# A change to a kernel

A Trainium2 kernel in raw Bass. Each change is traced through the code before it is run; then its result is given, and at the end why.

## The inputs

From the reference program:

~~~python
kernel_name = 'mk_perceiver_d1_seqx_r4_1b18ce'
~~~

The reference program's inputs, by name, type and shape:

~~~text
x: float32 [16, 64, 256]
ctx_1024: float32 [16, 1601, 256]
L0_xattn_Wq: float32 [256, 256]
L0_xattn_bq: float32 [256]
L0_xattn_Wk: float32 [256, 256]
L0_xattn_bk: float32 [256]
L0_xattn_Wv: float32 [256, 256]
L0_xattn_bv: float32 [256]
L0_xattn_Wo: float32 [256, 256]
L0_xattn_bo: float32 [256]
L0_attn_W_in: float32 [1160, 256]
L0_attn_W_conv: float32 [512, 1, 4]
L0_attn_b_conv: float32 [512]
L0_attn_A_log: float32 [8, 64, 64]
L0_attn_D: float32 [8, 64]
L0_attn_dt_bias: float32 [8]
L0_attn_norm_w: float32 [512]
L0_attn_W_out: float32 [256, 512]
L0_ffn_Ws1: float32 [256, 1024]
L0_ffn_bs1: float32 [1024]
L0_ffn_Ws2: float32 [512, 256]
L0_ffn_bs2: float32 [256]
L0_ffn_We1: float32 [12, 256, 1536]
L0_ffn_be1: float32 [12, 1536]
L0_ffn_We2: float32 [12, 768, 256]
L0_ffn_be2: float32 [12, 256]
L0_ffn_Wr: float32 [256, 12]
L0_ffn_br: float32 [12]
~~~

## The kernel

This version passes the check below. Parts that the changes do not touch are left out, as marked.

~~~python
from contextlib import ExitStack
import numpy as np
import concourse.bass as bass
from concourse import mybir
F32 = mybir.dt.float32
F32R = mybir.dt.float32r
BF16 = mybir.dt.bfloat16
U32 = mybir.dt.uint32
ALU = mybir.AluOpType
ACT = mybir.ActivationFunctionType
AX_X = mybir.AxisListType.X
P = 128
NB, L, D = 16, 64, 256
TOK = NB * L
TT = TOK // P
KD = D // P
LN_EPS = 1e-5
S = 1601
H, DH = 16, 16
ROWS = [P] * (S // P) + [S % P]
NT = len(ROWS)
HC = P // DH
HQ = 4
KW = 267
KCH = [(s0, min(KW, S - s0)) for s0 in range(0, S, KW)]
S_FIRST = len(KCH) // 2 * KW
# ... lines 27 to 29 left out
SUM_LAG = 2
LAG = 3
DI, NS, NH, HD = 512, 64, 8, 64
XC = DI // P
# ... lines 34 to 37 left out
E, HR, HS = 12, 768, 512
TAU = 1.5
RTILES = (2 * TOK + E * (P - 1)) // P
BUFS = 3
class Chain:
    def __init__(self, eng, sem):
        self.eng, self.sem, self.n = eng, sem, 0
    def did(self, ins):
        self.n += 1
        ins.then_inc(self.sem, 1)
        return self.n
    def wait(self):
        self.eng.wait_ge(self.sem, self.n)
# ... lines 51 to 57 stand in the diff
        chain = ctx.enter_context(nc.semaphore("l_chain"))
        block = ctx.enter_context(nc.Block())
# ... lines 60 to 65 stand in the diff
            c = Chain(pool, made)
            c.link(pool.memset(sb["ident"][:, :], 0.0))
            c.link(pool.memset(sb["hmask"][:, :], 1.0))
            c.link(pool.memset(sb["minus_half"][:, :], -0.5))
            c.link(pool.memset(sb["zeros"][:, :], 0.0))
            c.link(pool.affine_select(out=sb["ident"][:, :], in_=sb["ident"][:, :], compare_op=ALU.not_equal,
                                     fill=1.0, base=0, pattern=[[-1, P]], channel_multiplier=1))
            c.link(pool.affine_select(out=sb["hmask"][:, :], in_=sb["hmask"][:, :], compare_op=ALU.is_ge,
                                      fill=0.0, base=0, pattern=[[-DH, HC]], channel_multiplier=1))
            c.link(pool.affine_select(out=sb["hmask"][:, :], in_=sb["hmask"][:, :], compare_op=ALU.is_ge,
                                      fill=0.0, base=DH - 1, pattern=[[DH, HC]], channel_multiplier=-1))
        @block.vector
        def _(dve):
            dve.wait_ge(made, 7)
            for i in range(HQ):
                for c in range(KD):
                    ins = nc.vector.tensor_reduce(sb["qmask"][:, c * HQ + i:c * HQ + i + 1], sb["hmask"][:, i::HQ],
                                                  AX_X, ALU.add)
            ins.then_inc(chain, 1)
def layer_norm(nc, sb, tag, xln=None):
    with ExitStack() as ctx:
# ... lines 87 to 90 left out
        if xln is None:
            xln = ctx.enter_context(nc.sbuf_tensor(f"{tag}_xln", [P, TT, D], F32))
        ps = ctx.enter_context(nc.psum_tensor(f"{tag}_ps", [P, 4, 512], F32))
        chain = ctx.enter_context(nc.semaphore(f"{tag}_chain"))
        var_ready = ctx.enter_context(nc.semaphore(f"{tag}_var_ready"))
        rstd_ready = ctx.enter_context(nc.semaphore(f"{tag}_rstd_ready"))
        xln_ready = ctx.enter_context(nc.semaphore(f"{tag}_xln_ready"))
        turned = ctx.enter_context(nc.semaphore(f"{tag}_turned"))
        copied = ctx.enter_context(nc.semaphore(f"{tag}_copied"))
        block = ctx.enter_context(nc.Block())
        @block.vector
        def _(dve):
            c = Chain(dve, chain)
            for t in range(TT):
                c.did(nc.vector.bn_stats(stats[:, t, :], sb["x"][:, t, :]))
            c.wait()
            for t in range(TT):
                c.did(nc.vector.bn_aggr(mv[:, t, :], stats[:, t, :]))
            c.wait()
            nc.vector.tensor_scalar(vare[:, :], mv[:, :, 1], LN_EPS, None, ALU.add).then_inc(var_ready, 1)
            dve.wait_ge(rstd_ready, 1)
            for t in range(TT):
                nc.vector.tensor_scalar(xln[:, t, :], sb["x"][:, t, :], mv[:, t, 0:1], rstd[:, t:t + 1],
                                        ALU.subtract, ALU.mult).then_inc(xln_ready, 1)
        @block.gpsimd
        def _(pool):
            pool.wait_ge(var_ready, 1)
            pool.tensor_tensor(rstd[:, :], vare[:, :], sb["minus_half"][:, :], ALU.pow).then_inc(rstd_ready, 1)
        @block.tensor
        def _(pe):
            for t in range(TT):
                pe.wait_ge(xln_ready, t + 1)
                if t >= 4:
                    pe.wait_ge(copied, t - 3)
                for c in range(KD):
                    ins = nc.tensor.transpose(ps[:, t % 4, c * P:(c + 1) * P], xln[:, t, c * P:(c + 1) * P],
                                              sb["ident"][:, :])
                ins.then_inc(turned, 1)
        @block.scalar
        def _(act):
            for t in range(TT):
                act.wait_ge(turned, t + 1)
                nc.scalar.copy(sb["xlnT"][:, :, t * P:(t + 1) * P],
                               ps[:, t % 4, 0:KD * P].rearrange("p (c s) -> p c s", c=KD)).then_inc(copied, 1)
def load_ssm(sp, d, m, loaded):
    w = d["w_inT"].rearrange("(c p) n -> p c n", p=P)
    bcol, ccol = 2 * DI, 2 * DI + NS
    for dst, src in ((m["wx"][:, :, :], w[:, :, DI:2 * DI]), (m["wz"][:, :, :], w[:, :, 0:DI]),
                     (m["wb"][:, :, 0:NS], w[:, :, bcol:bcol + NS]), (m["wb"][:, :, NS:P], w[:, :, bcol:bcol + NS]),
                     (m["wc"][:, :, 0:NS], w[:, :, ccol:ccol + NS]), (m["wc"][:, :, NS:P], w[:, :, ccol:ccol + NS]),
                     (m["wdt"][:, :, :], w[:, :, ccol + NS:ccol + NS + NH]),
                     (m["convw"][:, :, :], d["w_conv"]), (m["convb"][:, :], d["b_conv"]),
                     (m["dtb"][:, :], d["dt_bias"].rearrange("(h a) -> h a", a=1)), (m["A"][:, :], d["a_log"]),
                     (m["dskip"][:, :], d["dskip"]), (m["nw"][:, :], d["norm_w"]),
# ... lines 145 to 150 stand in the diff
    c.link(pool.memset(m["seldt"][:, :, :], 0.0))
    c.link(pool.memset(m["fold"][:, :, :], 0.0))
    c.link(pool.memset(m["ones"][:, :], 1.0))
    for i in range(3):
        v = m["sel"][32 * i:32 * i + 32, :, :, :]
        c.link(pool.affine_select(out=v, in_=v, compare_op=ALU.not_equal, fill=1.0, base=0,
                                  pattern=[[-2, 16], [-1, 2], [0, NS]], channel_multiplier=1))
    flat = m["fold"][:, :, :].rearrange("p j k -> p (j k)")
    for e in range(2):
        c.link(pool.memset(flat[NS * e:NS * (e + 1), e::34], 1.0))
# ... lines 161 to 175 stand in the diff
        made = ctx.enter_context(nc.semaphore("q_made"))
        block = ctx.enter_context(nc.Block())
# ... lines 178 to 196 stand in the diff
            for m in range(KD):
                for n in range(2):
                    for k in range(KD):
                        ins = nc.tensor.matmul(ps[:, 2 * m + n, :], wq[:, k, m * P:(m + 1) * P],
                                               sb["xlnT"][:, k, n * 512:(n + 1) * 512],
                                               start=(k == 0), stop=(k == KD - 1))
                    ins.then_inc(done, 1)
        @block.scalar
        def _(act):
            act.wait_ge(loaded, 32)
            nc.scalar.mul(bqs[:, :], bq[:, :], DH ** -0.5).then_inc(scaled, 1)
            act.wait_ge(scaled, 1)
            for j in range(2 * KD):
                m, n = j // 2, j % 2
                act.wait_ge(done, j + 1)
                nc.scalar.activation(q[:, m, n * 512:(n + 1) * 512], ps[:, j, :], ACT.Identity,
                                     bias=bqs[:, m:m + 1], scale=DH ** -0.5).then_inc(scaled, 1)
                act.wait_ge(scaled, j + 2)
                nc.scalar.copy(a["qTh"][:, m, n * 512:(n + 1) * 512], q[:, m, n * 512:(n + 1) * 512])\
                    .then_inc(high, 1)
        @block.vector
        def _(dve):
            for j in range(2 * KD):
                m, n = j // 2, j % 2
                dve.wait_ge(high, j + 1)
                part = a["qTh"][:, m, n * 512:(n + 1) * 512].bitcast(F32)
                nc.vector.tensor_tensor(a["qTl"][:, m, n * 512:(n + 1) * 512], q[:, m, n * 512:(n + 1) * 512],
                                        part, ALU.subtract)
def attention(nc, d, sb, a):
    with ExitStack() as ctx:
        def sbuf(name, shape, dt=F32):
# ... lines 228 to 234 stand in the diff
        mx = sbuf("mx", [P, SLOTS, H])
        vb = sbuf("vb", [P, SLOTS, D])
        half = sbuf("half", [P, H, L // 2])
# ... lines 238 to 240 left out
        vn = sbuf("vn", [P, SLOTS, D])
        otmp = sbuf("otmp", [P, KD, HQ, L])
        ps_s = [ctx.enter_context(nc.psum_tensor(f"ps_s{i}", [P, 2, 512], F32)) for i in range(2)]
# ... lines 244 to 250 stand in the diff
        kT_ready = sem("kT_ready")
        v_product = sem("v_product")
        vb_ready = sem("vb_ready")
# ... lines 254 to 266 left out
        block = ctx.enter_context(nc.Block())
# ... lines 268 to 277 left out
        def is_first(n):
            return isinstance(n, int) and n == 0
        def is_last(n):
            return isinstance(n, int) and n == NB - 1
        def before(t, par, back):
            i = (NT * par + t - back) % (2 * NT)
            return ROWS[i % NT], SLOT[i], i % 2
# ... lines 285 to 295 stand in the diff
            def spread_part(n, par, j):
                c, part = j // 2, j % 2
                src = (a["qTh"], a["qTl"])[part]
                pool.tensor_tensor(
                    qbd[par][part][:, c, :, :],
                    src[:, c, bass.ds(n * L, L)].bitcast(F32).unsqueeze(1).broadcast_to([P, HC, L]),
                    sb["hmask"][:, :].unsqueeze(2).broadcast_to([P, HC, L]), ALU.mult).then_inc(qbd_ready, 1)
            def scale_values(g, par, t):
                rows, slot, i = before(t, par, SUM_LAG)
# ... lines 305 to 312 left out
            def batch(n, par):
# ... lines 314 to 316 left out
                for t in range(NT):
                    g = n * NT + t
                    rows, slot, i = before(t, par, 0)
# ... lines 320 to 324 left out
                    pool.tensor_tensor(half[0:rows, :, :], prob[0:rows, slot, :, 0:L // 2],
                                       prob[0:rows, slot, :, L // 2:L], ALU.add).then_inc(half_ready, 1)
# ... lines 327 to 329 left out
                    pool.tensor_tensor(quarter[0:rows, i, :, :], half[0:rows, :, 0:L // 4],
                                       half[0:rows, :, L // 4:L // 2], ALU.add).then_inc(quarter_ready, 1)
# ... lines 332 to 338 left out
        def _(act):
            def keys(n, par, j):
                m, (s0, w) = j % KD, KCH[j // KD]
                act.wait_ge(k_product, n * NK + j + 1)
                nc.scalar.activation(kT[par][0][:, m, s0:s0 + w], ps_k[j % 2][:, 0:w], ACT.Identity,
                                     bias=a["bk"][:, m:m + 1]).then_inc(kh_ready, 1)
            def batch(n, par):
# ... lines 346 to 348 left out
                for t in range(NT):
                    g = n * NT + t
                    rows, slot, _ = before(t, par, 0)
                    if t >= NT - NK and not is_last(n):
                        keys(n + 1, 1 - par, t - NT + NK)
# ... lines 354 to 359 stand in the diff
            def keys(n, par, j):
                m, (s0, w) = j % KD, KCH[j // KD]
                if j % (NK // 2) == 0:
                    pe.wait_ge(ctx_loaded[par][j // (NK // 2)], (n - par) * 8 + 16)
                if not (is_first(n) and j < 2):
                    pe.wait_ge(kT_ready, n * NK + j - 1)
                for k in range(KD):
                    ins = nc.tensor.matmul(ps_k[j % 2][:, 0:w], a["wk"][:, k, m * P:(m + 1) * P],
                                           ctxT[par][:, k, s0:s0 + w], start=(k == 0), stop=(k == KD - 1))
                ins.then_inc(k_product, 1)
            def values_product(g, n, par, t, back):
                rows, slot, i = before(t, par, back)
# ... lines 372 to 383 left out
            def batch(n, par):
# ... lines 385 to 387 left out
                for t in range(NT):
                    g = n * NT + t
                    rows, slot, i = before(t, par, 0)
                    s0 = t * P
# ... lines 392 to 396 left out
                    ins.then_inc(v_product, 1)
# ... lines 398 to 408 left out
                    if t >= NT - NK and not is_last(n):
                        keys(n + 1, 1 - par, t - NT + NK)
                    if not (isinstance(g, int) and g < LAG):
                        values_product(g - LAG, n - 1 if t < LAG else n, par, t, LAG)
# ... lines 413 to 418 stand in the diff
            def sum_tile(g, par, t):
                rows, slot, i = before(t, par, SUM_LAG)
                dve.wait_ge(quarter_ready, g + 1)
                if not (isinstance(g, int) and g < 2):
                    dve.wait_ge(rz_ready, g - 1)
                nc.vector.tensor_reduce(z[0:rows, i, :], quarter[0:rows, i, :, :], AX_X, ALU.add)\
                    .then_inc(z_ready, 1)
            def invert_tile(g, par, t):
                rows, slot, i = before(t, par, SUM_LAG)
# ... lines 428 to 430 left out
                nc.vector.reciprocal(rz[0:rows, i, :], z[0:rows, i, :]).then_inc(rz_ready, 1)
            def take_output(n):
                o = ps_o[:, :].rearrange("p (c i l) -> p (c i) l", c=KD, i=HQ)
                dve.wait_ge(pv_done, n * NT + NT)
                if not is_first(n):
                    dve.wait_ge(o_read, n)
                nc.vector.tensor_tensor(
                    otmp[:, :, :, :].rearrange("p c i l -> p (c i) l"), o,
                    sb["qmask"][:, :].unsqueeze(2).broadcast_to([P, KD * HQ, L]), ALU.mult).then_inc(o_masked, 1)
# ... lines 440 to 444 left out
            def low_keys(n, par, j):
                m, (s0, w) = j % KD, KCH[j // KD]
                dve.wait_ge(kh_ready, n * NK + j + 1)
                nc.vector.scalar_tensor_tensor(out=kT[par][1][:, m, s0:s0 + w], in0=ps_k[j % 2][:, 0:w],
                                               scalar=a["bk"][:, m:m + 1],
                                               in1=kT[par][0][:, m, s0:s0 + w].bitcast(F32),
                                               op0=ALU.add, op1=ALU.subtract).then_inc(kT_ready, 1)
            def batch(n, par):
# ... lines 453 to 455 left out
                for t in range(NT):
                    g = n * NT + t
                    rows, slot, i = before(t, par, 0)
                    early = isinstance(g, int) and g < 4
                    summed = not (isinstance(g, int) and g < SUM_LAG)
                    if summed:
                        sum_tile(g - SUM_LAG, par, t)
                    dve.wait_ge(v_product, g + 1)
                    if not early:
                        dve.wait_ge(vn_ready, g - 3)
                    nc.vector.tensor_tensor(vb[0:rows, slot, :], ps_v[0:rows, 0:D], a["bv"][0:rows, :], ALU.add)\
# ... lines 467 to 471 left out
                    nc.vector.tensor_reduce(mx[0:rows, slot, :], scores, AX_X, ALU.max).then_inc(max_ready, 1)
# ... lines 473 to 475 left out
                    nc.vector.tensor_tensor(prob[0:rows, slot, :, :], scores,
                                            mx[0:rows, slot, :].unsqueeze(2).broadcast_to([rows, H, L]),
                                            ALU.subtract).then_inc(sub_ready, 1)
# ... lines 479 to 484 left out
            def tail():
                for k in range(SUM_LAG):
                    g = NB * NT - SUM_LAG + k
                    sum_tile(g, 0, k)
# ... lines 489 to 494 stand in the diff
        ps = ctx.enter_context(nc.psum_tensor("op_ps", [P, TT, 512], F32))
        biased = ctx.enter_context(nc.semaphore("op_biased"))
        done = ctx.enter_context(nc.semaphore("op_done"))
        block = ctx.enter_context(nc.Block())
        @block.tensor
        def _(pe):
            for t in range(TT):
                for c in range(KD):
                    ins = nc.tensor.matmul(ps[:, t, 0:D], a["oT"][:, c, t * P:(t + 1) * P], a["wo"][:, c, :],
                                           start=(c == 0), stop=(c == KD - 1))
                ins.then_inc(done, 1)
        @block.vector
        def _(dve):
            for t in range(TT):
                nc.vector.tensor_tensor(sb["x"][:, t, :], sb["x"][:, t, :], a["bo"][:, :], ALU.add).then_inc(biased, 1)
            for t in range(TT):
# ... lines 511 to 517 stand in the diff
        def sem(name):
            return ctx.enter_context(nc.semaphore(name))
# ... lines 520 to 526 stand in the diff
        bc_ready = sem("sp_bc_ready")
        z_ready = sem("sp_z_ready")
# ... lines 529 to 534 left out
        dt_ready = sem("sp_dt_ready")
        hi_ready = sem("sp_hi_ready")
# ... lines 537 to 543 stand in the diff
            kind, c = jobs[j]
            if kind == "dt":
# ... lines 546 to 552 left out
        def banks(j, rows=P):
            return ps[j % 4][0:rows, :, :].rearrange("p a s -> p (a s)")
        def source(s):
# ... lines 556 to 565 stand in the diff
                    if s == 0:
                        sp.dma_start(m["dt3"][NH * i:NH * (i + 1), :], part[i][0:NH, 0, :]).then_inc(moved[0], 16)
                        continue
# ... lines 569 to 576 stand in the diff
            for j, (kind, c) in enumerate(jobs):
                if j >= 4:
                    out_of(pe, j - 4)
                w = {"x": m["wx"][:, :, c * P:(c + 1) * P], "z": m["wz"][:, :, c * P:(c + 1) * P],
                     "b": m["wb"][:, :, :], "c": m["wc"][:, :, :], "dt": m["wdt"][:, :, :]}[kind]
                rows = NH if kind == "dt" else P
                for n in range(2):
                    for k in range(KD):
                        ins = nc.tensor.matmul(ps[j % 4][0:rows, n, :], w[:, k, :],
                                               sb["xlnT"][:, k, n * 512:(n + 1) * 512],
                                               start=(k == 0), stop=(k == KD - 1))
                ins.then_inc(product, 1)
        @block.scalar
        def _(act):
            def conv_first(c):
                act.wait_ge(product, c + 2)
                if c >= 2:
                    act.wait_ge(x_ready, c - 1)
                nc.scalar.activation(conv[:, c % 2, :, :].rearrange("p b l -> p (b l)"), banks(c + 1), ACT.Identity,
                                     bias=m["convb"][:, c:c + 1], scale=m["convw"][:, c, 3:4]).then_inc(conv_bias, 1)
# ... lines 597 to 600 left out
            def high(s):
# ... lines 602 to 605 left out
                if s >= 2:
                    act.wait_ge(moved[s % 2], 16 * sum(moves(r) for r in range(s % 2, s, 2)))
                nc.scalar.copy(part[0][0:rows_of(s), s % 2, :], source(s)).then_inc(hi_ready, 1)
            def middle(s):
                act.wait_ge(left_ready, s + 1)
                nc.scalar.copy(part[1][0:rows_of(s), s % 2, :], left[0:rows_of(s), s % 2, :]).then_inc(mid_ready, 1)
            act.wait_ge(loaded, SSM_LOADS * 16)
            nc.scalar.activation(m["A"][:, :], m["A"][:, :], ACT.Exp).then_inc(a_exp, 1)
            act.wait_ge(product, 1)
# ... lines 615 to 641 left out
        def _(dve):
# ... lines 643 to 654 left out
            def leave(s):
# ... lines 656 to 658 left out
                nc.vector.tensor_tensor(left[0:rows_of(s), s % 2, :], source(s), part[0][0:rows_of(s), s % 2, :],
                                        ALU.subtract).then_inc(left_ready, 1)
            def low(s):
                dve.wait_ge(mid_ready, s + 1)
                nc.vector.tensor_tensor(part[2][0:rows_of(s), s % 2, :], left[0:rows_of(s), s % 2, :],
                                        part[1][0:rows_of(s), s % 2, :], ALU.subtract).then_inc(lo_ready, 1)
            def keep(name, j):
                dve.wait_ge(product, j + 1)
# ... lines 667 to 670 left out
            nc.vector.scalar_tensor_tensor(out=dt_a[:, :, :], in0=dt_v[:, :, :], scalar=0.0, in1=dt_a[:, :, :],
                                           op0=ALU.max, op1=ALU.add).then_inc(dt_ready, 1)
# ... lines 673 to 685 left out
            keep("BT", XC + 1)
            low(3)
# ... lines 688 to 694 stand in the diff
        def sem(name):
            return ctx.enter_context(nc.semaphore(name))
        DECAYS, INPS, STATES, SEEN = 2, 4, 4, 4
        decay = sbuf("decay", [P, DECAYS, TOK])
        inp = sbuf("inp", [P, INPS, TOK])
        state = sbuf("state", [P, STATES, TOK])
        seen = sbuf("seen", [P, SEEN, TOK])
# ... lines 702 to 710 left out
        folded = sem("m_folded")
        y_skip = sem("m_y_skip")
        y_out = sem("m_y_out")
        block = ctx.enter_context(nc.Block())
# ... lines 715 to 727 left out
        def _(pe):
            def fold(c, k, g):
                q, j = order[k]
                pe.wait_ge(seen_ready, g + 1)
                if k == 0 and not isinstance(c, int):
                    pe.wait_ge(y_skip, c)
                for n in range(2):
                    ins = nc.tensor.matmul(ps_y[32 * q:32 * q + 32, n, :], m["fold"][:, j, :],
                                           seen[:, k % SEEN, n * 512:(n + 1) * 512],
# ... lines 737 to 742 stand in the diff
                    if k % 32 == 0:
                        if has(c, k, 1):
# ... lines 745 to 763 left out
        def _(act):
            def chunk(c):
                for k in range(UNITS):
                    q, j = order[k]
                    g = c * UNITS + k
                    if k % 32 == 0:
                        act.wait_ge(dt_ready, c * 2 + k // 32 + 1)
                    if has(c, k, DECAYS):
                        act.wait_ge(state_ready, g - DECAYS + 1)
                    nc.scalar.activation(decay[:, k % DECAYS, :], flat(ps_dt), ACT.Exp,
                                         scale=m["A"][:, bass.ds(c * UNITS + 16 * q + j, 1)]).then_inc(decay_ready, 1)
            chunks(act, chunk)
        @block.vector
        def _(dve):
# ... lines 778 to 784 left out
            def take_output(c):
                dve.wait_ge(folded, c * UNITS + UNITS)
                x = m["xs"][:, bass.ds(c, 1), :].rearrange("p a s -> p (a s)")
                nc.vector.scalar_tensor_tensor(out=x, in0=x, scalar=m["dskip"][:, bass.ds(c, 1)], in1=flat(ps_y),
                                               op0=ALU.mult, op1=ALU.add).then_inc(y_skip, 1)
            def gate_output(c):
# ... lines 791 to 793 left out
                nc.vector.tensor_tensor(y, x, y, ALU.mult).then_inc(y_out, 1)
# ... lines 795 to 815 left out
        def _(pool):
            def chunk(c):
                for k in range(UNITS):
                    g = c * UNITS + k
                    pool.wait_ge(state_ready, g + 1)
                    if has(c, k, SEEN):
                        pool.wait_ge(folded, g - SEEN + 1)
# ... lines 823 to 893 stand in the diff
    sp.wait_ge(cleared, 1)
    for i in range(3):
        r = 32 * i
        sp.dma_start(f["bias"][r:r + E, 0:2 * HR], d["be1"]).then_inc(f["bias_loaded"], 16)
        sp.dma_start(f["bias"][r:r + E, 2 * HR:2 * HR + D], d["be2"]).then_inc(f["bias_loaded"], 16)
        sp.dma_start(f["bias"][r + E:r + E + 1, 0:2 * HS], d["bs1"]).then_inc(f["bias_loaded"], 16)
        sp.dma_start(f["bias"][r + E:r + E + 1, 2 * HR:2 * HR + D], d["bs2"]).then_inc(f["bias_loaded"], 16)
    sp.dma_start(f["ws1"][:, :, :], d["ws1"].rearrange("(c p) n -> p c n", p=P)).then_inc(f["ws_loaded"], 16)
    sp.dma_start(f["ws2"][:, :, :], d["ws2"].rearrange("(c p) n -> p c n", p=P)).then_inc(f["ws_loaded"], 16)
def clear_biases(pool, f, cleared):
    pool.memset(f["bias"][:, :], 0.0).then_inc(cleared, 1)
def build_routing(pool, f, made):
    def iota(out, pattern, mult=0):
# ... lines 907 to 913 left out
    c.link(pool.affine_select(out=f["before"][:, :], in_=f["before"][:, :], compare_op=ALU.is_ge, fill=0.0,
                              base=-1, pattern=[[1, P]], channel_multiplier=-1))
# ... lines 916 to 919 left out
    for i in range(3):
        rows = slice(32 * i, 32 * i + 32)
# ... lines 922 to 943 stand in the diff
            return ctx.enter_context(nc.sbuf_tensor(name, shape, dt))
        def sem(name):
            return ctx.enter_context(nc.semaphore(name))
# ... lines 947 to 957 left out
        tiles = sbuf("tiles", [P, E])
# ... lines 959 to 985 left out
        chain, logits_ready = sem("e_chain"), sem("e_logits_ready")
# ... lines 987 to 999 left out
        block = ctx.enter_context(nc.Block())
# ... lines 1001 to 1025 left out
        def _(sp):
# ... lines 1027 to 1044 left out
        def _(pool):
# ... lines 1046 to 1070 left out
        def _(pe):
            def up(kind, T, turn, b, half):
                w, q = width(kind), T * 2 + half
                if kind == "shared":
                    weights, rows = f["ws1"][:, :, :], sb["xlnT"][:, :, T * P:(T + 1) * P]
                    biases, n = f["sel_shared"][:, :], 2 * HS
                else:
                    weights, rows = w1[b][:, :].rearrange("p (c n) -> p c n", c=KD), xT[b][:, :, :]
                    biases, n = sel[:, bass.ds(T - TT, 1), :].rearrange("p a s -> p (a s)"), 2 * HR
# ... lines 1080 to 1087 left out
                    nc.tensor.matmul(ps[half][:, 0:w], biases, f["biases"][:, col:col + w], start=True, stop=False)
# ... lines 1089 to 1101 left out
            def down(kind, T, turn, b, half):
                q, chunks = T * 2 + half, width(kind) // P
                if kind == "shared":
                    weights, biases = f["ws2"][:, :, :], f["sel_shared"][:, :]
                else:
                    weights = w2[b][:, :].rearrange("p (c n) -> p c n", c=HR // P)
                    biases = sel[:, bass.ds(T - TT, 1), :].rearrange("p a s -> p (a s)")
# ... lines 1109 to 1113 left out
                    nc.tensor.matmul(ps_y[:, 0:D], biases, f["biases"][:, 2 * HR:2 * HR + D], start=True, stop=False)
# ... lines 1115 to 1144 left out
                nc.tensor.matmul(ps_r, f["before"][:, :], f["taken"][:, :, :].rearrange("p t e -> p (t e)"),
                                 start=True, stop=False,
                                 skip_group_check=True)
# ... lines 1148 to 1167 left out
        def _(act):
# ... lines 1169 to 1195 left out
        def _(dve):
# ... lines 1197 to 1261 left out
            def take_y(kind, T, turn, b):
# ... lines 1263 to 1266 left out
                else:
                    if not known(turn, 1):
                        dve.wait_ge(y_stored[b], turn * 16)
                    nc.vector.tensor_copy(y[b][:, :], ps_y[:, 0:D]).then_inc(y_taken, 1)
# ... lines 1271 to 1299 left out
def perceiver_layer(nc, d):
    with ExitStack() as ctx:
        def sbuf(name, shape, dt=F32, to=ctx):
            return to.enter_context(nc.sbuf_tensor(name, shape, dt))
        sb = {"x": sbuf("x_sb", [P, TT, D]), "xlnT": sbuf("xlnT", [P, KD, TOK]), "ident": sbuf("ident", [P, P]),
# ... lines 1305 to 1312 stand in the diff
            ("wr", [P, KD, E], F32), ("br", [P, E], F32), ("experts", [P, E], F32), ("row", [P, 1], F32),
            ("part_row", [96, 1], F32), ("tile_no", [P, RTILES], F32), ("full", [P, TT], F32), ("one", [P, E], F32),
            ("before", [P, P], BF16), ("all", [P, P], BF16), ("taken", [P, TT + 1, E], BF16),
            ("sel_shared", [96, P], BF16), ("biases", [96, 2 * HR + D], BF16))})
        with ExitStack() as ssm:
            ssm_loaded = ssm.enter_context(nc.semaphore("ssm_loaded"))
            m = {n: sbuf(n, s, dt, to=ssm) for n, s, dt in (
                ("wx", [P, KD, DI], F32), ("wz", [P, KD, DI], F32), ("wb", [P, KD, P], F32), ("wc", [P, KD, P], F32),
                ("wdt", [P, KD, NH], F32), ("convw", [P, XC, 4], F32), ("convb", [P, XC], F32), ("dtb", [NH, 1], F32),
                ("A", [P, XC * UNITS], F32), ("sel", [96, 16, 2, NS], BF16), ("seldt", [3 * NH, NH, P], BF16),
# ... lines 1323 to 1332 stand in the diff
            f.update({n: sbuf(n, s, dt, to=ssm) for n, s, dt in (
                ("xln", [P, TT, D], F32), ("ws1", [P, KD, 2 * HS], F32), ("ws2", [P, HS // P, D], F32))})
            with ExitStack() as part:
# ... lines 1336 to 1344 stand in the diff
    import numpy as _np
    import concourse.bacc as _bacc
# ... lines 1347 to 1381 left out
~~~

## The check

Each version is built for the chip and then run in the instruction-level simulator with its race detector on. The run must end, and the outputs must be finite and agree with the reference within bounds. A version can fail by a data race, a semaphore race, a deadlock, NaN or inf, wrong values, a read of memory that it has not written, or a refusal by the build. The simulator fills memory that was never written with NaN and refuses most reads of bytes that still belong to an earlier tile.

## Change 1, to the kernel above

~~~diff
--- before.py
+++ after.py
@@ -51,7 +51,11 @@
     def link(self, ins):
         self.did(ins)
         self.wait()
-def load_inputs(nc, d, sb):
+def load_context(sp, d, a, n, par, h):
+    s0, s1 = ((0, S_FIRST), (S_FIRST, S))[h]
+    sp.dma_start(a["ctxT"][par][:, :, s0:s1], d["ctxT"][n].rearrange("(c p) s -> p c s", p=P)[:, :, s0:s1])\
+      .then_inc(a["ctx_loaded"][par][h], 16)
+def load_inputs(nc, d, sb, a, m, ssm_loaded, slots_cleared):
     with ExitStack() as ctx:
         loaded = ctx.enter_context(nc.semaphore("l_loaded"))
         made = ctx.enter_context(nc.semaphore("l_made"))
@@ -60,6 +64,22 @@
         @block.sync
         def _(sp):
             sp.dma_start(sb["x"][:, :, :], d["x"].rearrange("(t p) d -> p t d", p=P)).then_inc(loaded, 16)
+            sp.dma_start(a["wq"][:, :, :], d["wq"].rearrange("(c p) n -> p c n", p=P)).then_inc(a["q_loaded"], 16)
+            sp.dma_start(a["bq"][:, :], d["bq"]).then_inc(a["q_loaded"], 16)
+            sp.dma_start(a["wk"][:, :, :], d["wk"].rearrange("(c p) n -> p c n", p=P)).then_inc(a["loaded"], 16)
+            load_context(sp, d, a, 0, 0, 0)
+            for name in ("wv", "wo"):
+                sp.dma_start(a[name][:, :, :], d[name].rearrange("(c p) n -> p c n", p=P)).then_inc(a["loaded"], 16)
+            sp.dma_start(a["bk"][:, :], d["bk"]).then_inc(a["loaded"], 16)
+            sp.dma_start(a["bv"][:, :], d["bv"].partition_broadcast(P)).then_inc(a["loaded"], 16)
+            sp.dma_start(a["bo"][:, :], d["bo"].partition_broadcast(P)).then_inc(a["loaded"], 16)
+            load_context(sp, d, a, 0, 0, 1)
+            for h in range(2):
+                load_context(sp, d, a, 1, 1, h)
+            load_ssm(sp, d, m, ssm_loaded)
+            sp.wait_ge(made, 4)
+            sp.dma_start(d["x_slots"].rearrange("(t p) d -> p t d", p=P),
+                         sb["zeros"][:, :].unsqueeze(1).broadcast_to([P, RTILES, D])).then_inc(slots_cleared, 16)
             sp.wait_ge(loaded, 16)
         @block.gpsimd
         def _(pool):
@@ -145,6 +165,7 @@
                      (m["w_out"][:, :, :], d["w_outT"].rearrange("(c p) n -> p c n", p=P))):
         sp.dma_start(dst, src).then_inc(loaded, 16)
 SSM_LOADS = 14
+A_LOADS = 6
 def build_selectors(pool, m, made):
     c = Chain(pool, made)
     c.link(pool.memset(m["sel"][:, :, :, :], 0.0))
@@ -161,15 +182,12 @@
     for i in range(3):
         c.link(pool.affine_select(out=m["seldt"][:, :, :], in_=m["seldt"][:, :, :], compare_op=ALU.not_equal,
                                   fill=1.0, base=-NH * i, pattern=[[-1, NH], [0, P]], channel_multiplier=1))
-def query_projection(nc, d, sb, a, m, ssm_loaded, slots_cleared):
+def query_projection(nc, sb, a, m):
     with ExitStack() as ctx:
-        wq = ctx.enter_context(nc.sbuf_tensor("wq", [P, KD, D], F32))
-        bq = ctx.enter_context(nc.sbuf_tensor("bq", [P, KD], F32))
+        wq, bq, loaded = a["wq"], a["bq"], a["q_loaded"]
         q = ctx.enter_context(nc.sbuf_tensor("q", [P, KD, TOK], F32))
         bqs = ctx.enter_context(nc.sbuf_tensor("bqs", [P, KD], F32))
         ps = ctx.enter_context(nc.psum_tensor("q_ps", [P, 4, 512], F32))
-        loaded = ctx.enter_context(nc.semaphore("q_loaded"))
-        rest = ctx.enter_context(nc.semaphore("q_rest"))
         scaled = ctx.enter_context(nc.semaphore("q_scaled"))
         done = ctx.enter_context(nc.semaphore("q_done"))
         high = ctx.enter_context(nc.semaphore("q_high"))
@@ -178,19 +196,6 @@
         @block.gpsimd
         def _(pool):
             build_selectors(pool, m, made)
-        @block.sync
-        def _(sp):
-            sp.dma_start(wq[:, :, :], d["wq"].rearrange("(c p) n -> p c n", p=P)).then_inc(loaded, 16)
-            sp.dma_start(bq[:, :], d["bq"]).then_inc(loaded, 16)
-            for name, t in (("wk", a["wk"]), ("wv", a["wv"]), ("wo", a["wo"])):
-                sp.dma_start(t[:, :, :], d[name].rearrange("(c p) n -> p c n", p=P)).then_inc(rest, 16)
-            sp.dma_start(a["bk"][:, :], d["bk"]).then_inc(rest, 16)
-            sp.dma_start(a["bv"][:, :], d["bv"].partition_broadcast(P)).then_inc(rest, 16)
-            sp.dma_start(a["bo"][:, :], d["bo"].partition_broadcast(P)).then_inc(rest, 16)
-            load_ssm(sp, d, m, ssm_loaded)
-            sp.dma_start(d["x_slots"].rearrange("(t p) d -> p t d", p=P),
-                         sb["zeros"][:, :].unsqueeze(1).broadcast_to([P, RTILES, D])).then_inc(slots_cleared, 16)
-            sp.wait_ge(rest, 96)
         @block.tensor
         def _(pe):
             pe.wait_ge(loaded, 32)
@@ -228,7 +233,7 @@
             return ctx.enter_context(nc.sbuf_tensor(name, shape, dt))
         def sem(name):
             return ctx.enter_context(nc.semaphore(name))
-        ctxT = [sbuf(f"ctxT{b}", [P, KD, S]) for b in range(2)]
+        ctxT, ctx_loaded = a["ctxT"], a["ctx_loaded"]
         kT = [[sbuf(f"kT{b}{part}", [P, KD, S], F32R) for part in "hl"] for b in range(2)]
         qbd = [[sbuf(f"qbd{b}{part}", [P, KD, HC, L], F32R) for part in "hl"] for b in range(2)]
         prob = sbuf("prob", [P, SLOTS, H, L])
@@ -244,7 +249,6 @@
         ps_v = ctx.enter_context(nc.psum_tensor("ps_v", [P, 512], F32))
         ps_k = [ctx.enter_context(nc.psum_tensor(f"ps_k{i}", [P, 512], F32)) for i in range(2)]
         ps_o = ctx.enter_context(nc.psum_tensor("ps_o", [P, 512], F32))
-        ctx_loaded = [[sem(f"ctx_loaded{b}_{h}") for h in range(2)] for b in range(2)]
         qbd_ready = sem("qbd_ready")
         k_product = sem("k_product")
         kh_ready = sem("kh_ready")
@@ -285,11 +289,11 @@
         @block.sync
         def _(sp):
             def batch(n, par):
-                for h, (s0, s1, tiles) in enumerate(((0, S_FIRST, -(-S_FIRST // P)), (S_FIRST, S, NT))):
-                    if not (isinstance(n, int) and n < 2):
-                        sp.wait_ge(v_product, (n - 2) * NT + tiles)
-                    sp.dma_start(ctxT[par][:, :, s0:s1], d["ctxT"][n].rearrange("(c p) s -> p c s", p=P)[:, :, s0:s1])\
-                      .then_inc(ctx_loaded[par][h], 16)
+                if isinstance(n, int) and n < 2:
+                    return
+                for h, tiles in enumerate((-(-S_FIRST // P), NT)):
+                    sp.wait_ge(v_product, (n - 2) * NT + tiles)
+                    load_context(sp, d, a, n, par, h)
             pairs(sp, batch)
         @block.gpsimd
         def _(pool):
@@ -354,6 +358,7 @@
                     act.wait_ge(sub_ready, g + 1)
                     nc.scalar.activation(prob[0:rows, slot, :, :], prob[0:rows, slot, :, :], ACT.Exp)\
                         .then_inc(exp_ready, 1)
+            act.wait_ge(a["loaded"], 16 * A_LOADS)
             pairs(act, batch)
         @block.tensor
         def _(pe):
@@ -413,6 +418,7 @@
             def tail():
                 for k in range(LAG):
                     values_product(NB * NT - LAG + k, NB - 1, 0, k, LAG)
+            pe.wait_ge(a["loaded"], 16 * A_LOADS)
             pairs(pe, batch, tail)
         @block.vector
         def _(dve):
@@ -489,6 +495,7 @@
                     invert_tile(g, 0, k)
                 take_output(NB - 1)
                 fold_output(NB - 1)
+            dve.wait_ge(a["loaded"], 16 * A_LOADS)
             pairs(dve, batch, tail)
 def output_projection(nc, sb, a):
     with ExitStack() as ctx:
@@ -511,7 +518,9 @@
                 dve.wait_ge(done, t + 1)
                 dve.wait_ge(biased, t + 1)
                 nc.vector.tensor_tensor(sb["x"][:, t, :], sb["x"][:, t, :], ps[:, t, 0:D], ALU.add)
-def ssm_projections(nc, sb, m, loaded):
+def moves(s):
+    return 3 if s == 0 else 12
+def ssm_projections(nc, d, sb, m, f, loaded, moved):
     with ExitStack() as ctx:
         def sbuf(name, shape, dt=F32):
             return ctx.enter_context(nc.sbuf_tensor(name, shape, dt))
@@ -520,7 +529,7 @@
         conv = sbuf("conv", [P, 2, NB, L])
         dt_v = sbuf("dt_v", [NH, NB, L])
         dt_a = sbuf("dt_a", [NH, NB, L])
-        part = [sbuf(f"part{i}", [P, 2, TOK], BF16) for i in range(3)]
+        part = m["part"]
         left = sbuf("left", [P, 2, TOK])
         ps = [ctx.enter_context(nc.psum_tensor(f"sp_ps{i}", [P, 2, 512], F32)) for i in range(4)]
         product = sem("sp_product")
@@ -537,7 +546,9 @@
         left_ready = sem("sp_left_ready")
         mid_ready = sem("sp_mid_ready")
         lo_ready = sem("sp_lo_ready")
-        moved = [sem("sp_moved0"), sem("sp_moved1")]
+        cleared, made, left_bias = sem("sp_cleared"), sem("sp_made"), sem("sp_left_bias")
+        f["bias"] = sbuf("bias", [96, 2 * HR + D])
+        f["rounded"] = sbuf("rounded", [96, 2 * HR + D], BF16)
         block = ctx.enter_context(nc.Block())
         jobs = [("dt", 0)] + [("x", c) for c in range(XC)] + [("b", 0), ("c", 0)] + [("z", c) for c in range(XC)]
         def out_of(eng, j):
@@ -556,10 +567,14 @@
             return dt_a[:, :, :].rearrange("p b l -> p (b l)") if s == 0 else m["xs"][:, s - 1, :]
         def rows_of(s):
             return NH if s == 0 else P
-        def moves(s):
-            return 3 if s == 0 else 12
+        @block.gpsimd
+        def _(pool):
+            clear_biases(pool, f, cleared)
+            build_routing(pool, f, made)
+            bias_parts(pool, f, left_bias)
         @block.sync
         def _(sp):
+            load_experts(sp, d, f, cleared)
             for s in range(XC + 1):
                 sp.wait_ge(lo_ready, s + 1)
                 for i in range(3):
@@ -569,8 +584,6 @@
                     for q in range(4):
                         sp.dma_start(m["xs3"][32 * i:32 * i + 32, 4 * (s - 1) + q, :],
                                      part[i][32 * q:32 * q + 32, s % 2, :]).then_inc(moved[s % 2], 16)
-            for i in range(2):
-                sp.wait_ge(moved[i], 16 * sum(moves(s) for s in range(i, XC + 1, 2)))
         @block.tensor
         def _(pe):
             pe.wait_ge(loaded, SSM_LOADS * 16)
@@ -688,7 +701,7 @@
             keep("CT", XC + 2)
             leave(4)
             low(4)
-def state_space(nc, sb, m):
+def state_space(nc, sb, m, moved):
     with ExitStack() as ctx:
         def sbuf(name, shape, dt=F32):
             return ctx.enter_context(nc.sbuf_tensor(name, shape, dt))
@@ -737,6 +750,9 @@
                                            start=(j == 0), stop=(j == 15), skip_group_check=True)
                 ins.then_inc(folded, 1)
             def chunk(c):
+                splits = (0, 1) if isinstance(c, int) else range(XC + 1)
+                for i in range(2):
+                    pe.wait_ge(moved[i], 16 * sum(moves(s) for s in splits if s % 2 == i))
                 for k in range(UNITS):
                     q, j = order[k]
                     g = c * UNITS + k
@@ -823,71 +839,61 @@
                     pool.tensor_tensor(seen[:, k % SEEN, :], state[:, k % STATES, :], m["CT"][:, :], ALU.mult)\
                         .then_inc(seen_ready, 1)
             chunks(pool, chunk)
-def ssm_output(nc, d, sb, m, f):
+def ssm_output(nc, sb, m):
     with ExitStack() as ctx:
         ms = ctx.enter_context(nc.sbuf_tensor("so_ms", [P, TT], F32))
         rr = ctx.enter_context(nc.sbuf_tensor("so_rr", [P, TT], F32))
         ps_m = ctx.enter_context(nc.psum_tensor("so_ps_m", [P, 512], F32))
-        ps = ctx.enter_context(nc.psum_tensor("so_ps", [P, 4, 512], F32))
+        ps = ctx.enter_context(nc.psum_tensor("so_ps", [P, TT, D], F32))
         squared = ctx.enter_context(nc.semaphore("so_squared"))
         scaled = ctx.enter_context(nc.semaphore("so_scaled"))
+        folded = ctx.enter_context(nc.semaphore("so_folded"))
         summed = ctx.enter_context(nc.semaphore("so_summed"))
         mean_ready = ctx.enter_context(nc.semaphore("so_mean_ready"))
         rr_ready = ctx.enter_context(nc.semaphore("so_rr_ready"))
         product = ctx.enter_context(nc.semaphore("so_product"))
-        added = ctx.enter_context(nc.semaphore("so_added"))
-        f["bias"] = ctx.enter_context(nc.sbuf_tensor("bias", [96, 2 * HR + D], F32))
-        f["rounded"] = ctx.enter_context(nc.sbuf_tensor("rounded", [96, 2 * HR + D], BF16))
-        cleared = ctx.enter_context(nc.semaphore("so_cleared"))
-        made = ctx.enter_context(nc.semaphore("so_made"))
-        left_ready = ctx.enter_context(nc.semaphore("so_left_ready"))
-        part_ready = ctx.enter_context(nc.semaphore("so_part_ready"))
         block = ctx.enter_context(nc.Block())
-        @block.sync
-        def _(sp):
-            load_experts(sp, d, f, cleared)
         @block.scalar
         def _(act):
             for c in range(XC):
                 nc.scalar.activation(m["xs"][:, c, :], m["yg"][:, c, :], ACT.Square).then_inc(squared, 1)
-            bias_parts_high(act, nc, f, left_ready, part_ready)
         @block.tensor
         def _(pe):
-            pe.wait_ge(squared, XC)
+            pe.wait_ge(scaled, XC)
             for t in range(TT):
                 for c in range(XC):
-                    ins = nc.tensor.matmul(ps_m[:, t:t + 1], m["xs"][:, c, t * P:(t + 1) * P], m["ones"][:, :],
-                                           start=(c == 0), stop=(c == XC - 1))
-            ins.then_inc(summed, 1)
-            pe.wait_ge(scaled, XC)
-            for t in range(TT):
-                if t >= 4:
-                    pe.wait_ge(added, t - 3)
-                for c in range(XC):
-                    ins = nc.tensor.matmul(ps[:, t % 4, 0:D], m["yg"][:, c, t * P:(t + 1) * P], m["w_out"][:, c, :],
+                    ins = nc.tensor.matmul(ps[:, t, :], m["yg"][:, c, t * P:(t + 1) * P], m["w_out"][:, c, :],
                                            start=(c == 0), stop=(c == XC - 1))
                 ins.then_inc(product, 1)
+                if t == TT // 2:
+                    pe.wait_ge(folded, XC - 1)
+                    for u in range(TT):
+                        ins = nc.tensor.matmul(ps_m[:, u:u + 1], m["xs"][:, 0, u * P:(u + 1) * P], m["ones"][:, :],
+                                               start=True, stop=True)
+                    ins.then_inc(summed, 1)
         @block.vector
         def _(dve):
             for c in range(XC):
                 nc.vector.tensor_scalar(m["w_out"][:, c, :], m["w_out"][:, c, :], m["nw"][:, c:c + 1], None, ALU.mult)\
                     .then_inc(scaled, 1)
+            for c in range(1, XC):
+                dve.wait_ge(squared, c + 1)
+                if c > 1:
+                    dve.wait_ge(folded, c - 1)
+                nc.vector.tensor_tensor(m["xs"][:, 0, :], m["xs"][:, 0, :], m["xs"][:, c, :], ALU.add)\
+                    .then_inc(folded, 1)
             dve.wait_ge(summed, 1)
             nc.vector.tensor_scalar(ms[:, :], ps_m[:, 0:TT], 1.0 / DI, RMS_EPS, ALU.mult, ALU.add)\
                 .then_inc(mean_ready, 1)
             dve.wait_ge(rr_ready, 1)
             for t in range(TT):
                 dve.wait_ge(product, t + 1)
-                nc.vector.scalar_tensor_tensor(out=sb["x"][:, t, :], in0=ps[:, t % 4, 0:D], scalar=rr[:, t:t + 1],
-                                               in1=sb["x"][:, t, :], op0=ALU.mult, op1=ALU.add).then_inc(added, 1)
+                nc.vector.scalar_tensor_tensor(out=sb["x"][:, t, :], in0=ps[:, t, :], scalar=rr[:, t:t + 1],
+                                               in1=sb["x"][:, t, :], op0=ALU.mult, op1=ALU.add)
         @block.gpsimd
         def _(pool):
-            clear_biases(pool, f, cleared)
-            build_routing(pool, f, made)
             pool.wait_ge(mean_ready, 1)
             pool.tensor_tensor(rr[:, :], ms[:, :], sb["minus_half"][:, :], ALU.pow).then_inc(rr_ready, 1)
-            pool.wait_ge(rr_ready, 1)
-            bias_parts_left(pool, f, left_ready, part_ready)
 def load_experts(sp, d, f, cleared):
     sp.dma_start(f["wr"][:, :, :], d["wr"].rearrange("(c p) n -> p c n", p=P)).then_inc(f["wr_loaded"], 16)
     sp.dma_start(f["br"][:, :], d["br"].partition_broadcast(P)).then_inc(f["wr_loaded"], 16)
@@ -922,22 +928,15 @@
         c.link(iota(f["part_row"][rows, :], [[0, 1]], 1))
         c.link(pool.affine_select(out=f["sel_shared"][rows, :], in_=f["sel_shared"][rows, :], compare_op=ALU.not_equal,
                                   fill=1.0, base=-E, pattern=[[0, P]], channel_multiplier=1))
-def bias_parts_high(act, nc, f, left_ready, part_ready):
-    act.wait_ge(f["bias_loaded"], 16 * 12)
-    nc.scalar.copy(f["rounded"][:, :], f["bias"][:, :]).then_inc(part_ready, 1)
-    nc.scalar.copy(f["biases"][0:32, :], f["bias"][0:32, :])
-    act.wait_ge(left_ready, 2)
-    nc.scalar.copy(f["rounded"][:, :], f["bias"][:, :]).then_inc(part_ready, 1)
-    nc.scalar.copy(f["biases"][32:64, :], f["bias"][32:64, :])
-    act.wait_ge(left_ready, 3)
-    nc.scalar.copy(f["biases"][64:96, :], f["bias"][64:96, :])
-def bias_parts_left(pool, f, left_ready, part_ready):
-    c = Chain(pool, left_ready)
-    for i in range(2):
-        pool.wait_ge(part_ready, i + 1)
-        for r in range(32 * (i + 1), 96, 32):
-            c.link(pool.tensor_tensor(f["bias"][r:r + 32, :], f["bias"][r:r + 32, :], f["rounded"][r:r + 32, :],
-                                      ALU.subtract))
+def bias_parts(pool, f, chain):
+    c = Chain(pool, chain)
+    pool.wait_ge(f["bias_loaded"], 16 * 12)
+    for i in range(3):
+        rows = [slice(r, r + 32) for r in range(32 * i, 96, 32)]
+        c.link(pool.tensor_copy(f["biases"][rows[0], :], f["bias"][rows[0], :]))
+        for r in rows[1:]:
+            c.link(pool.tensor_copy(f["rounded"][r, :], f["bias"][r, :]))
+            c.link(pool.tensor_tensor(f["bias"][r, :], f["bias"][r, :], f["rounded"][r, :], ALU.subtract))
 def experts(nc, d, sb, f):
     with ExitStack() as ctx:
         def sbuf(name, shape, dt=F32):
@@ -1305,8 +1304,6 @@
               "hmask": sbuf("hmask", [P, HC]), "qmask": sbuf("qmask", [P, KD * HQ]),
               "minus_half": sbuf("minus_half", [P, TT]), "zeros": sbuf("zeros", [P, D])}
         slots_cleared = ctx.enter_context(nc.semaphore("slots_cleared"))
-        load_inputs(nc, d, sb)
-        layer_norm(nc, sb, "ln1")
         f = {n: ctx.enter_context(nc.semaphore(n)) for n in ("wr_loaded", "bias_loaded", "ws_loaded")}
         f["slots_cleared"] = slots_cleared
         f.update({n: sbuf(n, s, dt) for n, s, dt in (
@@ -1323,10 +1320,18 @@
                 ("fold", [P, 16, 32], F32), ("ones", [P, 1], F32), ("dskip", [P, XC], F32), ("nw", [P, XC], F32),
                 ("w_out", [P, XC, D], F32))}
             with ExitStack() as part:
-                a = {n: sbuf(n, s, F32R if n[:2] == "qT" else F32, to=part) for n, s in (
+                a = {n: part.enter_context(nc.semaphore(f"a_{n}")) for n in ("q_loaded", "loaded")}
+                a["ctx_loaded"] = [[part.enter_context(nc.semaphore(f"ctx_loaded{b}_{h}")) for h in range(2)]
+                                   for b in range(2)]
+                a["ctxT"] = [sbuf(f"ctxT{b}", [P, KD, S], to=part) for b in range(2)]
+                a.update({n: sbuf(n, s, F32R if n[:2] == "qT" else F32, to=part) for n, s in (
                     ("qTh", [P, KD, TOK]), ("qTl", [P, KD, TOK]), ("oT", [P, KD, TOK]), ("wk", [P, KD, D]),
-                    ("wv", [P, KD, D]), ("wo", [P, KD, D]), ("bk", [P, KD]), ("bv", [P, D]), ("bo", [P, D]))}
-                query_projection(nc, d, sb, a, m, ssm_loaded, slots_cleared)
+                    ("wv", [P, KD, D]), ("wo", [P, KD, D]), ("bk", [P, KD]), ("bv", [P, D]), ("bo", [P, D]))})
+                with ExitStack() as early:
+                    a.update({"wq": sbuf("wq", [P, KD, D], to=early), "bq": sbuf("bq", [P, KD], to=early)})
+                    load_inputs(nc, d, sb, a, m, ssm_loaded, slots_cleared)
+                    layer_norm(nc, sb, "ln1")
+                    query_projection(nc, sb, a, m)
                 attention(nc, d, sb, a)
                 output_projection(nc, sb, a)
             layer_norm(nc, sb, "ln2")
@@ -1336,9 +1341,11 @@
                 m.update({n: sbuf(n, s, dt, to=part) for n, s, dt in (
                     ("xs", [P, XC, TOK], F32), ("yg", [P, XC, TOK], F32), ("BT", [P, TOK], F32), ("CT", [P, TOK], F32),
                     ("xs3", [96, 4 * XC, TOK], BF16), ("dt3", [3 * NH, TOK], BF16))})
-                ssm_projections(nc, sb, m, ssm_loaded)
-                state_space(nc, sb, m)
-                ssm_output(nc, d, sb, m, f)
+                m["part"] = [sbuf(f"part{i}", [P, 2, TOK], BF16, to=part) for i in range(3)]
+                moved = [part.enter_context(nc.semaphore(f"moved{i}")) for i in range(2)]
+                ssm_projections(nc, d, sb, m, f, ssm_loaded, moved)
+                state_space(nc, sb, m, moved)
+                ssm_output(nc, sb, m)
             layer_norm(nc, sb, "ln3", f["xln"])
             experts(nc, d, sb, f)
 def kernel(**inputs):
~~~

### Trace

1. Hunks in order.
- `load_context` is new; `load_inputs` issues `wq`, `bq` (`q_loaded`), six loads on `a["loaded"]`, four context halves, `load_ssm`, and the `x_slots` clear behind `made >= 4`.
- `A_LOADS = 6`.
- `query_projection` loses its sync block and `wait_ge(rest, 96)`.
- `attention`: `ctxT`, `ctx_loaded` come from `a`; the sync `batch` skips n < 2; act, pe, dve wait on `a["loaded"] >= 96`.
- `ssm_projections`: `part` and `moved` come from outside; `bias`, `rounded`, the Pool routing block and `load_experts` move in; the closing `moved` waits go.
- `state_space`: pe waits on `moved` per chunk.
- `ssm_output`: `so_ps` becomes [P, TT, D]; `added` goes; squares are summed on dve (`folded`); `ps_m` is written at t == 4.
- `bias_parts` replaces the two bias helpers, all on Pool.
- `perceiver_layer`: new scopes for `wq`, `bq`, `ctxT`, `part`, `moved`.

2. `load_inputs` counts. `q_loaded`: 2 DMAs, 32, matching `wait_ge(loaded, 32)` on pe and act. `a["loaded"]`: `wk`, `wv`, `wo`, `bk`, `bv`, `bo` give 96 = 16 * 6, a full count. The `zeros` memset is the fourth `c.link`, so `made >= 4` precedes the clear. `wq` and `bq` are freed with `early` only after the 32 wait. `bo` and `wo` in `output_projection` follow `attention`, where the 96 waits stand.

3. Context. Batches 0 and 1 each put 16 on `ctx_loaded[par][h]`. `keys` waits `(n - par) * 8 + 16`: n=0, 16; n=1, 16; n=2, 32; n=15, 128 = 8 loads of parity 1. For n=2 the reload waits `v_product >= 7` (S_FIRST = 801, ceil(801/128) = 7), then `>= 13`; n=15 waits 169 + 7 and 169 + 13. Each count has its DMA.

4. Expert loads in `ssm_projections`. `load_experts` waits `cleared >= 1` from the Pool memset, the first Pool instruction; 3 x 4 bias DMAs give 192 = `16 * 12`, the wait in `bias_parts`. `f["ws1"]`, `f["ws2"]` are allocated before the scope that calls `ssm_projections`, and the routing tensors earlier still. No cycle: sp waits on Pool's first instruction, Pool on sp's DMAs.

5. `bias_parts`. i=0: `biases[0:32]` gets the rounded top part; rows 32:64 and 64:96 lose their rounded value. i=1: `biases[32:64]` gets the remainder; rows 64:96 are reduced again. i=2: `biases[64:96]`. This is the same three-term split. Every instruction is `c.link`, so each waits for the previous one; both inputs of each subtract start on the same partition, all in SBUF, and `rounded[r]` is written before it is read.

6. `moved`. moved[0] takes s = 0, 2, 4: 3, 12, 12 DMAs; moved[1] takes s = 1, 3: 12, 12. For an int `c`: splits (0, 1) give `moved[0] >= 48` and `moved[1] >= 192`. Otherwise 16 * 27 = 432 and 16 * 24 = 384, the totals. Can 48 be met by s=2 increments? `high(2)` waits `moved[0] >= 48` before `part[..][.., 0]` is rewritten, and the s=2 DMAs wait `lo_ready >= 3`, downstream of `high(2)`; so all s=0 DMAs have landed before s=2 is issued. Likewise `high(3)` waits `moved[1] >= 192`. Chunk 0 needs `dt3` and `xs3[:, 0:4]`, from s = 0 and 1. Which `c` are ints is set in `chunks`, left out; `fold` skips the `y_skip` wait for an int `c`, which fits c = 0 only. `part` now outlives the block, so the late DMAs keep a live source.

7. `ssm_output`, SBUF side. dve c=1 waits `squared >= 2`, covering `xs[:,0]` and `xs[:,1]`; c=2 waits `squared >= 3`, `folded >= 1`; c=3 waits `squared >= 4`, `folded >= 2`. pe waits `folded >= 3` = XC - 1 before reading `xs[:,0]`. The sum over chunks then over partitions equals the old four-step accumulation. Deadlock? dve's `summed` wait needs pe past t=4, which needs only `scaled >= 4` and `folded >= 3`, both earlier on dve. No cycle.

8. `ssm_output`, PSUM space. `so_ps` is [128, 8, 256] fp32: 1 KiB per t, 8 KiB in all, 4 banks; with `ps_m`, 5 of 8. A bank holds 2 KiB, so from a bank-aligned start t=0,1 share the first bank, 2,3 the second, 4,5 the third, 6,7 the fourth. The old shape gave each live t a bank of its own. Values: `start=(c == 0)` for t=1 clears the bits of the bank, not t=0's data, and t=0's group is already complete, so the numbers survive.

9. Are reads and writes of one bank ordered? pe order: t=0..4, the `ps_m` matmuls with `summed`, then t=5, 6, 7 with no wait at all, since `added` is gone. dve reads after `rr_ready`, which follows `summed`.
- t=0..3: their banks were finished before the `summed` matmuls; the Trainium skill (TensorE: Matmul & The Clock Gate) states matmuls end in program order. Clean.
- t=4: waits `product >= 5`, reads `ps[:, 4, :]`. pe's t=5 matmuls write `ps[:, 5, :]`, same bank, all 128 partitions, issued after `summed`. Nothing dve has waited for (`product >= 5`, `rr_ready`) follows t=5, and after `summed` pe waits on nothing from dve.
- t=5: waits `product >= 6`; pe may write t=6 in the next bank. Clean.
- t=6: waits `product >= 7`, while t=7 writes the same bank unordered.
- t=7: waits `product >= 8`, the last write.
The Trainium skill (PSUM — Partial Sum Buffer) states that two engines on one bank and quadrant collide even on disjoint columns, and that guards go by bank, not address. The pairs (dve t=4, pe t=5) and (dve t=6, pe t=7) have no ordering edge. In time pe probably finishes t=5..7 during the `ms`/`rr` round trip, but no semaphore says so. That is a PSUM bank conflict.

10. `ps_m` lies in its own [P, 512] tensor, one full bank; dve reads it after `summed >= 1`, and pe never writes it again. Eight single matmuls with `start=True` overwrite only their own column.

11. Weighing. Counts in steps 2 to 6 resolve, with `chunks` unseen; the bias split and the sum of squares keep their values. The one fault the printed lines show is step 9: `so_ps` packs two tiles per bank, and the dve read of t=4 is unordered against the pe write of t=5, again for t=6 and t=7. The missing edge exists on every schedule, though an overlap in time may not occur. The forecast is a data race in `ssm_output`, a bank conflict on `so_ps`.

Verdict before the run: it fails with a data race (chance of passing: 30 in 100).

### Result

The version failed with a data race.

~~~text
PsumBankConflict: PSUM bank conflict (core 0): DVE READ(so_ps) and the earlier PE WRITE(so_ps) both use PSUM bank 3, partitions 0-31, and nothing orders them: the earlier instruction is PE instruction #4052 and engine DVE is only synchronized with PE instructions through #4048.
Prior Instruction I-8492 :  PE Matmult out=[dt.float32@so_ps_set+1280:[[2048, 128], [1, 256]]] in=[dt.float32@w_out_set+768:[[1024, 128], [1, 256]], dt.float32@yg_set+3712:[[4096, 128], [1, 128]]] start_tensor_calc=False stop_tensor_calc=True tile_size=(128, 128) tile_position=(0, 0)  update:S[so_product]++1
Current Instruction I-8527 : DVE TensorScalarPtr wait:S[so_product]>=5 out=[dt.float32@x_sb_set+1024:[[2048, 128], [1, 256]]] in=[dt.float32@so_ps_set+1024:[[2048, 128], [1, 256]], dt.float32@so_rr_set+4:[[8, 128], [1, 1]], dt.float32@x_sb_set+1024:[[2048, 128], [1, 256]]] op0=AluOpType.mult reverse0=False op1=AluOpType.add reverse1=False apply_transpose=False is_tensor_scalar_addr=False is_scalar_tensor_tensor=True is_tensor_tensor_scan=False negate_second_output=False 
~~~

## Trying a fix

Step 9 found it. The DVE read waiting `product >= 5` is t=4, at so_ps+1024; PE #4052 closes t=5, at +1280. `summed` synchronizes DVE only through #4048. Both tiles lie in bank 3. The DVE wait must cover the bank's second tile, also for t=6.

~~~diff
--- before.py
+++ after.py
@@ -888,5 +888,5 @@
             dve.wait_ge(rr_ready, 1)
             for t in range(TT):
-                dve.wait_ge(product, t + 1)
+                dve.wait_ge(product, t // 2 * 2 + 2)
                 nc.vector.scalar_tensor_tensor(out=sb["x"][:, t, :], in0=ps[:, t, :], scalar=rr[:, t:t + 1],
                                                in1=sb["x"][:, t, :], op0=ALU.mult, op1=ALU.add)
~~~

The waits become 2, 2, 4, 4, 6, 6, 8, 8, so each DVE read follows both groups of its bank. PE gives exactly TT = 8 increments and waits for nothing that DVE does after `summed`, so no cycle arises. No memory is added and values do not change. The remaining risk is a second fault in `experts` or `ln3`, which ran after the reported stop. Chance of passing: 88 in 100.

The patched version passed the check.

The run confirms that order within each `so_ps` bank is enough; the patched version was not run on a chip. This cures the fault. It gives up overlap of the t=4 and t=6 reads with the next tile's matmuls; the reads up to t=3 already followed theirs through `summed`. "The DVE wait must cover" is too strong: a PE wait before t=5 and t=7 could also order them. "which ran after the reported stop" is false: that run ended there.

## Why change 1 failed

The deciding rule comes from the message and from the Trainium skill (PSUM — Partial Sum Buffer): two engines conflict on one bank and quadrant even on disjoint columns, so order is owed per bank and quadrant, not per slice. Before the change each live t had its own bank through `ps[:, t % 4, 0:D]`, and `added` guarded its reuse. A chip is harmed whenever the two accesses overlap in time: that page gives `PSUM_COLLISION`, status 1004 and wrong reads.

The trace in hindsight. Steps 8 and 9 decided it, and both hold. Step 8 assumed a bank-aligned start, and the message confirms the pairing for t=4 and t=5. The second pair of step 9, t=6 and t=7, was never reported, since the run stopped first; the patched version orders it too. Step 6 rested on the left-out `chunks`, steps 3 and 4 partly on left-out lines; the patched version keeps them unchanged and passes, which settles them for the simulator.

To carry over. When a change packs several matmul outputs into one 2 KiB PSUM bank, map each index to its bank and check that each VectorE or ScalarE access is ordered against every TensorE write into that bank in the same 32-partition quadrants, not only against the write of its own slice.
